# A change to a kernel

A Trainium2 kernel in Tile for eight cores. Each change is traced through the code before it is run; then its result is given, and at the end why.

## The inputs

From the reference program:

~~~python
kernel_name = 'mk_prb_d1_jaxref_r4_48e697'
_drawn_inputs = setup_float32
def setup_float32(seed: int=0):
    np.random.seed(seed)
    _w = jnp.asarray
    def _L0_attn_setup():
        import jax, jax.numpy as jnp
        import numpy as np
        B, N, D = (4, 1024, 256)
        H, F = (16, 128)
        HD = D // H
        key = jax.random.key(0)
        k1, k2, k3, k4, k5 = jax.random.split(key, 5)
        x = jax.random.normal(k1, (B, N, D), dtype=jnp.float32)
        W_qkv = jax.random.normal(k2, (3 * D, D), dtype=jnp.float32) * np.sqrt(2.0 / D)
        proj = jax.random.normal(k3, (H, HD, F), dtype=jnp.float32) / np.sqrt(HD)
        W_out = jax.random.normal(k4, (D, D), dtype=jnp.float32) * np.sqrt(2.0 / D)
        b_out = jnp.zeros((D,), dtype=jnp.float32)
        return {'x': x, 'W_qkv': W_qkv, 'proj': proj, 'W_out': W_out, 'b_out': b_out}
    _L0_attn_in = _L0_attn_setup()
    def _L0_ffn_setup():
        import jax, jax.numpy as jnp
        import numpy as np
        from jax import lax
        D = 256
        H = 1024
        E = 8
        TOPK = 2
        key = jax.random.key(0)
        ks = jax.random.split(key, 7)
        s = 0.02
        return {'x': jax.random.normal(ks[0], (2, 512, D), dtype=jnp.float32), 'W1': jax.random.normal(ks[1], (E, D, H), dtype=jnp.float32) * s, 'b1': jnp.zeros((E, H), dtype=jnp.float32), 'W2': jax.random.normal(ks[2], (E, H, D), dtype=jnp.float32) * s, 'b2': jnp.zeros((E, D), dtype=jnp.float32), 'Wr': jax.random.normal(ks[3], (D, E), dtype=jnp.float32) * s, 'br': jnp.zeros((E,), dtype=jnp.float32)}
    _L0_ffn_in = _L0_ffn_setup()
    _d = {'L0_attn_x': _L0_attn_in['x'], 'L0_attn_W_qkv': _L0_attn_in['W_qkv'], 'L0_attn_proj': _L0_attn_in['proj'], 'L0_attn_W_out': _L0_attn_in['W_out'], 'L0_attn_b_out': _L0_attn_in['b_out'], 'L0_ffn_W1': _L0_ffn_in['W1'], 'L0_ffn_b1': _L0_ffn_in['b1'], 'L0_ffn_W2': _L0_ffn_in['W2'], 'L0_ffn_b2': _L0_ffn_in['b2'], 'L0_ffn_Wr': _L0_ffn_in['Wr'], 'L0_ffn_br': _L0_ffn_in['br']}
    _x0 = _d['L0_attn_x']
    _d['L0_attn_x'] = jax.random.normal(jax.random.fold_in(jax.random.key(0), 1), (8, 512, 256), dtype=_x0.dtype)
    del _x0
    return _d
def setup_float32(seed=0):
    import zlib
    import numpy as np
    out = dict(_drawn_inputs(seed))
    spreads = {'L0_attn_b_out': (0.0, 0.1),
     'L0_ffn_b1': (0.0, 0.319),
     'L0_ffn_b2': (0.0, 0.1),
     'L0_ffn_br': (0.0, 0.1)}
    factors = {'L0_attn_proj': 3.951}
    for name, (base, spread) in spreads.items():
        noise = np.random.default_rng([zlib.crc32(name.encode()), seed]).standard_normal(out[name].shape)
        drawn = base * np.exp(spread * noise) if base else spread * noise
        out[name] = jnp.asarray(drawn.astype(out[name].dtype))
    for name, factor in factors.items():
        out[name] = (out[name] * factor).astype(out[name].dtype)
    return out
def setup_inputs():
    return {k: jnp.asarray(v).astype(jnp.bfloat16) for k, v in setup_float32(0).items()}
~~~

## The kernel

This version passes the check below.

~~~python
import numpy as np
import ml_dtypes
from concourse import mybir
import concourse.bass as bass
from concourse.libnrt import PhysicalAddress, get_dma_mask_from_physical, logical_to_physical_core_id
F32 = mybir.dt.float32
BF16 = mybir.dt.bfloat16
F16 = mybir.dt.float16
I32 = mybir.dt.int32
U32 = mybir.dt.uint32
ET = mybir.EngineType
AF = mybir.ActivationFunctionType
ALU = mybir.AluOpType
AX = mybir.AxisListType
ALLM = ("core_a", "core_b", "hbm")
NOSYNC = mybir.DependencyInfo(mybir.DependencyClass.NoSync, mybir.DependencyReason.SCHED_ONLY)
NB = 11
NX = 14
NS = 1536
ROW = 260
class InOrder:
    def __init__(self, tc, eng):
        self.tc, self.eng = tc, eng
    def __getattr__(self, name):
        call = getattr(self.eng, name)
        def run(*args, **kw):
            self.last = self.tc.keep_in_program_order(call(*args, **kw))
            return self.last
        return run
def input_shard_spec():
    return {"L0_attn_x": (ALLM, None, None)}
def kernel(tc, ins, outs):
    nc = tc.nc
    pe, dve, act, pool = (InOrder(tc, e) for e in (nc.tensor, nc.vector, nc.scalar, nc.gpsimd))
    out = outs[0]
    x_d = ins["L0_attn_x"]
    wqkv_d, proj_d = ins["L0_attn_W_qkv"], ins["L0_attn_proj"]
    wout_d, bout_d = ins["L0_attn_W_out"], ins["L0_attn_b_out"]
    w1_d, b1_d = ins["L0_ffn_W1"], ins["L0_ffn_b1"]
    w2_d, b2_d = ins["L0_ffn_W2"], ins["L0_ffn_b2"]
    wr_d, br_d = ins["L0_ffn_Wr"], ins["L0_ffn_br"]
    cb = np.zeros((128, 128 + 128 + 272 + 34), np.float32)
    cb[:, 0:128] = np.eye(128)
    cb[:, 128:256] = np.triu(np.ones((128, 128)), 1)
    bm = np.zeros((128, 4, 4, 17))
    for j in range(4):
        bm[32 * j:32 * j + 16, :, j, :] = 1.0
    cb[:, 256:528] = bm.reshape(128, 272)
    for c in range(4):
        for d in range(17):
            cb[32 * c + d, 528 + 17 * (c // 2) + d] = 1.0
    cb_d = nc.inline_tensor(cb.astype(ml_dtypes.bfloat16))
    it_d = nc.inline_tensor(np.broadcast_to(np.arange(512), (128, 512)).astype(np.float16))
    cf = np.zeros((128, 305), np.float32)
    cf[:, 0:128] = np.repeat(np.arange(16), 8)[None]
    cf[:, 128:136] = np.repeat(128 * np.arange(4), 2)[None]
    cf[:, 136:144] = 1025 + 64 * np.arange(8)
    cf[:, 144:152] = -1088 - 64 * np.arange(8)
    cf[:, 152:208] = np.tile(64.0 * np.arange(1, 8), 8)
    cf[:, 208:272] = np.tril(np.ones((8, 8)), -1).reshape(-1)
    cf[:, 272] = np.arange(128) // 8
    cf[:, 273:297] = np.stack([np.zeros(12), np.r_[np.arange(8), np.zeros(4)]], 1).reshape(-1)
    cf[:, 297:305] = np.arange(128)[:, None] % 8 == np.arange(8)[None]
    cf_d = nc.inline_tensor(cf)
    with tc.sbuf_pool(name="const", bufs=1) as cp, \
         tc.sbuf_pool(name="work", bufs=4) as wp, \
         tc.sbuf_pool(name="w1x", bufs=7) as xp, \
         tc.tile_pool(name="dram", bufs=1, space=bass.MemoryType.DRAM) as dp, \
         tc.psum_pool(name="phi", bufs=2) as pphi, \
         tc.psum_pool(name="mm", bufs=2) as pmm, \
         tc.psum_pool(name="acc", bufs=1) as pacc:
        warm = cp.tile([128, 512], BF16, name="warm")
        nc.gpsimd.memset(warm[:], 0.0)
        x_sb = cp.tile([128, 4, 256], BF16, name="x_sb")
        nc.sync.dma_start(out=x_sb[:], in_=x_d[0].rearrange("(i p) d -> p i d", p=128))
        cbs = cp.tile([128, 562], BF16, name="cbs")
        nc.scalar.dma_start(out=cbs[:], in_=cb_d[:, :])
        idn, triu, bmask = cbs[:, 0:128], cbs[:, 128:256], cbs[:, 256:528].rearrange("p (g f) -> p g f", g=4)
        wq_sb = cp.tile([128, 6, 256], BF16, name="wq_sb")
        wq_v = wqkv_d.rearrange("(r p) d -> p r d", p=128)
        nc.sync.dma_start(out=wq_sb[:], in_=wq_v)
        big = []
        def load(out, in_):
            d = nc.sync.dma_start(out=out, in_=in_)
            tc.keep_in_program_order(d)
            if len(big) > 1:
                tc.add_manual_dep(d.ins, big[-2].ins.name, mybir.DependencyInfo(mybir.DependencyClass.Sync, mybir.DependencyReason.DATA), reason="two in flight")
            big.append(d)
        wr_sb = cp.tile([128, 2, 8], BF16, name="wr_sb")
        nc.scalar.dma_start(out=wr_sb[:], in_=wr_d.rearrange("(c p) e -> p c e", p=128))
        br_sb = cp.tile([1, 8], BF16, name="br_sb")
        nc.scalar.dma_start(out=br_sb[:], in_=br_d[None, :])
        proj_sb = cp.tile([128, 4, 128], BF16, name="proj_sb")
        nc.gpsimd.memset(proj_sb[:], 0.0)
        cfs = cp.tile([128, 305], F32, name="cfs")
        nc.scalar.dma_start(out=cfs[:], in_=cf_d[:, :])
        pj = proj_d.rearrange("(g j) d f -> j d g f", j=4)
        for j in range(4):
            nc.sync.dma_start(out=proj_sb[32 * j:32 * j + 16, :, :], in_=pj[j])
        kv = cp.tile([128, 16, 32], BF16, name="kv")
        nc.gpsimd.memset(kv[:], 0.0)
        kvn = cp.tile([128, 16, 32], BF16, name="kvn")
        nc.gpsimd.memset(kvn[:], 0.0)
        p_bd = cp.tile([128, 4, 4, 32], BF16, name="p_bd")
        nc.gpsimd.memset(p_bd[:], 0.0)
        w1_sb = [cp.tile([128, 4, 2, 1024], BF16, name="w1_%d" % k, tag="w1_%d" % k) for k in range(2)]
        w2_sb = cp.tile([128, 8, 8, 256], BF16, name="w2_sb")
        for e in range(4):
            load(w1_sb[e // 4][:, e % 4], w1_d[e].rearrange("(c p) h -> p c h", p=128))
        b1_sb = cp.tile([64, 128], BF16, name="b1_sb")
        nc.sync.dma_start(out=b1_sb[:], in_=b1_d.rearrange("e (m p) -> (e m) p", p=128))
        iotat = cp.tile([128, 512], F16, name="iotat")
        nc.sync.dma_start(out=iotat[:], in_=it_d[:, :])
        wo_sb = cp.tile([128, 2, 256], BF16, name="wo_sb")
        nc.sync.dma_start(out=wo_sb[:], in_=wout_d.rearrange("(r p) d -> p r d", p=128))
        bb_sb = cp.tile([9, 256], BF16, name="bb_sb")
        nc.sync.dma_start(out=bb_sb[0:8, :], in_=b2_d[:, :])
        nc.sync.dma_start(out=bb_sb[8:9, :], in_=bout_d[None, :])
        for e in range(4, 8):
            load(w1_sb[e // 4][:, e % 4], w1_d[e].rearrange("(c p) h -> p c h", p=128))
        for e in range(8):
            load(w2_sb[:, e], w2_d[e].rearrange("(m p) d -> p m d", p=128))
        xg_t = dp.tile([NS, ROW], BF16, name="xg_d")
        xg_d = xg_t[:, :]
        zero = cp.tile([128, ROW], BF16, name="zero")
        nc.gpsimd.memset(zero[:], 0.0)
        mhalf = cp.tile([128, 4, 1], F32, name="mhalf")
        nc.gpsimd.memset(mhalf[:], -0.5)
        wt = cp.tile([128, 2, 2, 16, 32], BF16, name="wt")
        nc.vector.memset(wt[:], 0.0)
        vext = cp.tile([128, 4, 16, 32], BF16, name="vext")
        nc.vector.memset(vext[:], 0.0)
        nc.vector.memset(vext[:, :, :, 16:17], 1.0)
        vneg = cp.tile([128, 4, 16, 32], BF16, name="vneg")
        nc.gpsimd.memset(vneg[:], 0.0)
        onesq = cp.tile([128, 128], BF16, name="onesq")
        nc.gpsimd.memset(onesq[:], 1.0)
        wcat = cp.tile([128, 4, 9], BF16, name="wcat")
        nc.gpsimd.memset(wcat[:], 1.0)
        kvw = pacc.tile([128, 1024], F32, name="kvw", tag="acc")
        def keep_warm(n):
            for _ in range(n):
                pe.matmul(kvw[:, 512:1024], lhsT=warm[:, 0:128], rhs=warm[:], start=True, stop=True)
        keep_warm(7)
        gl = cp.tile([1, 1], BF16, name="gl")
        qkT = cp.tile([128, 2, 4, 512], BF16, name="qkT")
        wkv = cp.tile([128, 2, 512], BF16, name="wkv")
        def wtrans(r0):
            tp = pmm.tile([128, 2, 2, 128], BF16, name="tp", tag="mm")
            for r in range(2):
                for c in range(2):
                    pe.transpose(out=tp[:, c, r, :], in_=wq_sb[:, r0 + r, c * 128:(c + 1) * 128], identity=idn)
            return tp
        tk = wtrans(2)
        for c in range(2):
            act.copy(wt[:, c, 1, :, 0:16], tk[:, c].rearrange("p r (h d) -> p (r h) d", d=16))
        act.copy(wkv[:, :, 0:256], tk[:].rearrange("p c r f -> p c (r f)"))
        tq = wtrans(0)
        for c in range(2):
            act.copy(wt[:, c, 0, :, 0:16], tq[:, c].rearrange("p r (h d) -> p (r h) d", d=16))
        keep_warm(5)
        tv = wtrans(4)
        act.copy(wkv[:, :, 256:512], tv[:].rearrange("p c r f -> p c (r f)"))
        br4 = cp.tile([1, 4, 8], BF16, name="br4")
        pool.tensor_copy(br4[:], br_sb[:].rearrange("o (i e) -> o i e", i=1).to_broadcast([1, 4, 8]))
        mv = cp.tile([128, 4, 2], F32, name="mv")
        for i in range(4):
            st = wp.tile([128, 6], F32, name="st")
            nc.vector.bn_stats(out=st[:], in_=x_sb[:, i, :])
            nc.vector.bn_aggr(out=mv[:, i, :], in_=st[:])
        rstd = cp.tile([128, 4, 1], F32, name="rstd")
        nc.vector.tensor_scalar(out=rstd[:], in0=mv[:, :, 1:2], scalar1=1e-5, scalar2=None, op0=ALU.add)
        pw = nc.gpsimd.tensor_tensor(out=rstd[:], in0=rstd[:], in1=mhalf[:], op=ALU.pow)
        zf = nc.gpsimd.dma_start(out=xg_d.rearrange("(b p) r -> p b r", p=128), in_=zero[:].rearrange("p (o r) -> p o r", o=1).to_broadcast([128, NS // 128, ROW]))
        tc.add_manual_dep(zf.ins, pw.ins.name, NOSYNC, reason="the loads come first")
        pid_i = cp.tile([128, 8], I32, name="pid_i")
        pay = cp.tile([128, 4, 2, ROW], BF16, name="pay")
        xn = [pay[:, i, 0, 0:256] for i in range(4)]
        for i in range(4):
            dve.tensor_scalar(out=xn[i], in0=x_sb[:, i, :], scalar1=mv[:, i, 0:1],
                              scalar2=rstd[:, i, :], op0=ALU.subtract, op1=ALU.mult)
        for i in range(4):
            pool.tensor_copy(pay[:, i, 1, 0:256], xn[i])
        pool.tensor_copy(pay[:, :, :, 256], cfs[:, 128:136].rearrange("p (i c) -> p i c", i=4))
        pool.iota(pid_i[:], pattern=[[0, 8]], base=0, channel_multiplier=1)
        pool.tensor_copy(pay[:, :, :, 258], pid_i[:].rearrange("p (i c) -> p i c", i=4))
        xnT = cp.tile([128, 2, 512], BF16, name="xnT")
        tp = pmm.tile([128, 2, 512], BF16, name="tp", tag="mm")
        for i in range(4):
            for c in range(2):
                pe.transpose(out=tp[:, c, i * 128:(i + 1) * 128], in_=xn[i][:, c * 128:(c + 1) * 128], identity=idn)
        dve.tensor_copy(xnT[:, 0, :], tp[:, 0, :])
        act.copy(xnT[:, 1, :], tp[:, 1, :])
        keep_warm(2)
        def proj_mm(ps, qk, g):
            for c in range(2):
                pe.matmul(ps, lhsT=wt[:, c, qk, 4 * g:4 * g + 4, :].rearrange("p h d -> p (h d)"), rhs=xnT[:, c, :], start=(c == 0), stop=(c == 1))
        def qk_proj(qk, g, copy=act.copy):
            ps = pmm.tile([128, 512], F32, name="ps", tag="mm")
            proj_mm(ps[:], qk, g)
            copy(qkT[:, qk, g, :], ps[:])
        def nat_proj(lo, dst, ip, copy=act.copy):
            ps = pmm.tile([128, 2, 256], F32, name="ps", tag="mm")
            for ii in range(2):
                i = 2 * ip + ii
                for c in range(2):
                    pe.matmul(ps[:, ii, :], lhsT=xnT[:, c, i * 128:(i + 1) * 128], rhs=wkv[:, c, lo:lo + 256], start=(c == 0), stop=(c == 1))
            copy(dst[:, 2 * ip:2 * ip + 2, :, 0:16].rearrange("p i h d -> p (i h) d"), ps[:].rearrange("p i (h d) -> p (i h) d", d=16))
        units = []
        def phi_mm(u):
            ps = pphi.tile([128, 2, 512], F32, name="pb", tag="phi")
            if u < 8:
                g, jp = divmod(u, 2)
                for i in range(4):
                    for jj in range(2):
                        j = 2 * jp + jj
                        pe.matmul(ps[:, jj, i * 128:(i + 1) * 128], lhsT=qkT[32 * j:32 * j + 32, 1, g, i * 128:(i + 1) * 128], rhs=proj_sb[32 * j:32 * j + 32, g, :],
                                  start=True, stop=True, tile_position=(32 * j, 0))
            else:
                g, jp = divmod(u - 8, 2)
                for jj in range(2):
                    j = 2 * jp + jj
                    pe.matmul(ps[:, jj, :], lhsT=proj_sb[32 * j:32 * j + 32, g, :], rhs=qkT[32 * j:32 * j + 32, 0, g, :], start=True, stop=True, tile_position=(32 * j, 0))
            units.append((ps, wp.tile([128, 2, 512], BF16, name="e"), wp.tile([128, 2, 512], BF16, name="t")))
        def clamp(u, on_act=False):
            ps, e, t = units[u]
            if on_act:
                act.activation(t[:], ps[:], AF.Relu, scale=-1.0)
            else:
                dve.tensor_scalar(out=t[:], in0=ps[:], scalar1=0.0, scalar2=None, op0=ALU.min)
        def expo(u, neg=False):
            act.activation(units[u][1][:], units[u][2][:], AF.Exp, scale=-1.0 if neg else 1.0)
        first = set((b, c) for b in range(2) for c in range(4))
        def kv_mm(u, neg=False):
            g, jp = divmod(u, 2)
            _, e, t = units[u]
            for w, vv in ((t, vext if neg else vneg), (e, vext)):
                for ih in range(2):
                    for c in range(4):
                        jj, i = c // 2, 2 * ih + c % 2
                        pe.matmul(kvw[32 * c:32 * c + 32, u * 128:(u + 1) * 128], lhsT=vv[:, i, 4 * g + 2 * jp + jj, :], rhs=w[:, jj, i * 128:(i + 1) * 128],
                                  start=((u // 4, c) in first), stop=False, skip_group_check=True, tile_position=(0, 32 * c))
                        first.discard((u // 4, c))
        ats = {}
        attT = cp.tile([128, 8, 512], BF16, name="attT")
        def at_mm(u, copy):
            g, jp = divmod(u - 8, 2)
            _, e, t = units[u]
            at = pmm.tile([128, 512], F32, name="at", tag="mm")
            for jj in range(2):
                pe.matmul(at[64 * jj:64 * jj + 32, :], lhsT=p_bd[:, g, 2 * jp + jj, :], rhs=qkT[:, 0, g, :], start=True, stop=False, skip_group_check=True, tile_position=(0, 64 * jj))
            for jj in range(2):
                hd = 4 * g + 2 * jp + jj
                pe.matmul(at[64 * jj:64 * jj + 32, :], lhsT=kvn[:, hd, :], rhs=t[:, jj, :], start=False, stop=True, skip_group_check=True, tile_position=(0, 64 * jj))
                pe.matmul(at[64 * jj + 32:64 * jj + 64, :], lhsT=kv[:, hd, :], rhs=e[:, jj, :], start=True, stop=True, skip_group_check=True, tile_position=(0, 64 * jj + 32))
            copy(attT[:, u - 8, :], at[:])
        def tok(i):
            ats[i] = pmm.tile([128, 512], F32, name="at", tag="mm")
            for u in range(8):
                pe.matmul(ats[i][:, 34 * u:34 * u + 34], lhsT=attT[:, u, i * 128:(i + 1) * 128], rhs=cbs[:, 528:562], start=(u == 0), stop=(u == 7), skip_group_check=True)
        def norm(i):
            at = ats[i][:, 0:272].rearrange("p (h d) -> p h d", d=17)
            z = wp.tile([128, 16, 1], F32, name="z")
            dve.tensor_scalar(out=z[:], in0=at[:, :, 16:17], scalar1=1e-8, scalar2=None, op0=ALU.add)
            dve.reciprocal(z[:], z[:])
            an = wp.tile([128, 16, 16], BF16, name="an")
            dve.tensor_tensor(out=an[:], in0=at[:, :, 0:16], in1=z[:].to_broadcast([128, 16, 16]), op=ALU.mult)
            ats[i] = (ats[i], an)
        def fin_t(i):
            atb, an = ats[i]
            tp = atb[:, 272:400].bitcast(BF16).rearrange("p (c t) -> p c t", c=2)
            for c in range(2):
                pe.transpose(out=tp[:, c, :], in_=an[:].rearrange("p h d -> p (h d)")[:, c * 128:(c + 1) * 128], identity=idn)
            anT = wp.tile([128, 2, 128], BF16, name="anT")
            act.copy(anT[:], tp)
            ats[i] = anT
        def fin_o(i):
            for c in range(2):
                pe.matmul(acc[:, i, :], lhsT=ats[i][:, c, :], rhs=woT[:, c, :], start=False, stop=False, skip_group_check=True)
            pe.matmul(acc[:, i, :], lhsT=wT[:, i, :], rhs=bb_sb[:], start=False, stop=False, skip_group_check=True)
        lg = pmm.tile([128, 4, 8], F32, name="lg", tag="mm")
        pe.matmul(lg[:].rearrange("p i e -> p (i e)"), lhsT=onesq[0:1, :], rhs=br4[:].rearrange("o i e -> o (i e)"), start=True, stop=False, skip_group_check=True)
        for i in range(4):
            for c in range(2):
                pe.matmul(lg[:, i, :], lhsT=xnT[:, c, i * 128:(i + 1) * 128], rhs=wr_sb[:, c, :], start=False, stop=(c == 1), skip_group_check=True)
        kps = pphi.tile([128, 2, 512], F32, name="pb", tag="phi")
        for g in range(2):
            proj_mm(kps[:, g, :], 1, g)
        lgs = cp.tile([128, 4, 8], F32, name="lgs")
        dve.tensor_copy(lgs[:], lg[:])
        mx = cp.tile([128, 4, 8], F32, name="mx")
        for i in range(4):
            dve.max(out=mx[:, i, :], in_=lgs[:, i, :])
        mask = cp.tile([128, 4, 8], BF16, name="mask")
        dve.tensor_tensor(out=mask[:], in0=lgs[:], in1=mx[:, :, 1:2].to_broadcast([128, 4, 8]), op=ALU.is_ge)
        ew = cp.tile([128, 4, 8], F32, name="ew")
        dve.tensor_tensor(out=ew[:], in0=lgs[:], in1=mx[:, :, 0:1].to_broadcast([128, 4, 8]), op=ALU.subtract)
        act.copy(qkT[:, 1, 0, :], kps[:, 0, :])
        act.activation(ew[:], ew[:], AF.Exp)
        act.copy(qkT[:, 1, 1, :], kps[:, 1, :])
        pp = pmm.tile([128, 5, 8], F32, name="pp", tag="mm")
        pe.matmul(pp[:, 0:4, :].rearrange("p i e -> p (i e)"), lhsT=triu, rhs=mask[:].rearrange("p i e -> p (i e)"), start=True, stop=False, skip_group_check=True)
        for i in range(4):
            for k in range(i + 1, 5):
                pe.matmul(pp[:, k, :], lhsT=onesq[:], rhs=mask[:, i, :], start=False, stop=(i == k - 1), skip_group_check=True)
        keep_warm(2)
        phi_mm(0)
        phi_mm(1)
        clamp(0, True)
        clamp(1, True)
        pos = cp.tile([128, 5, 8], F32, name="pos")
        dve.tensor_copy(pos[:], pp[:])
        cnt = pos[:, 4, :]
        dve.tensor_tensor(out=ew[:], in0=ew[:], in1=mask[:], op=ALU.mult)
        ov = cp.tile([128, 8, 7], F32, name="ov")
        dve.tensor_tensor(out=ov[:], in0=cnt.rearrange("p (e o) -> p e o", o=1).to_broadcast([128, 8, 7]), in1=cfs[:, 152:208].rearrange("p (e k) -> p e k", k=7), op=ALU.is_gt)
        pb = cp.tile([128, 4, 8], F32, name="posb")
        dve.tensor_tensor(out=pb[:], in0=pos[:, 0:4, :], in1=cfs[:, 136:144].rearrange("p (o e) -> p o e", o=1).to_broadcast([128, 4, 8]), op=ALU.add)
        pm = cp.tile([128, 4, 8], F32, name="pm")
        dve.scalar_tensor_tensor(out=pm[:], in0=pos[:, 0:4, :], scalar=64.0, in1=mask[:], op0=ALU.is_ge, op1=ALU.mult)
        exi = cp.tile([128, 1, 8], F32, name="exi")
        dve.reduce_sum(out=exi[:, 0, :], in_=ov[:], axis=AX.X)
        tot = cp.tile([128, 1], F32, name="tot")
        dve.reduce_sum(out=tot[:], in_=cnt, axis=AX.X)
        nf = cp.tile([128, 1], F32, name="nf")
        fit = cp.tile([128, 1], F32, name="fit")
        nfi = cp.tile([1, 1], I32, name="nfi")
        sm = cp.tile([128, 4, 1], F32, name="sm")
        dve.reduce_sum(out=sm[:], in_=ew[:], axis=AX.X)
        dve.tensor_tensor(out=pb[:], in0=pb[:], in1=mask[:], op=ALU.mult)
        ovm = cp.tile([128, 8, 8], F32, name="ovm")
        dve.tensor_tensor(out=ovm[:], in0=exi[:].to_broadcast([128, 8, 8]), in1=cfs[:, 208:272].rearrange("p (e f) -> p e f", e=8), op=ALU.mult)
        dve.reciprocal(sm[:], sm[:])
        ex = cp.tile([128, 8, 1], F32, name="ex")
        dve.reduce_sum(out=ex[:], in_=ovm[:], axis=AX.X)
        dl = cp.tile([128, 1, 8], F32, name="dl")
        dve.scalar_tensor_tensor(out=dl[:, 0, :], in0=ex[:, :, 0], scalar=64.0, in1=cfs[:, 144:152], op0=ALU.mult, op1=ALU.add)
        wgt = cp.tile([128, 4, 8], F32, name="wgt")
        dve.tensor_tensor(out=wgt[:], in0=ew[:], in1=sm[:].to_broadcast([128, 4, 8]), op=ALU.mult)
        sk = cp.tile([128, 4, 8], F32, name="sk")
        dve.tensor_tensor(out=sk[:], in0=pm[:], in1=dl[:].to_broadcast([128, 4, 8]), op=ALU.mult)
        dve.tensor_tensor(out=exi[:, 0, :], in0=exi[:, 0, :], in1=ex[:, :, 0], op=ALU.add)
        dve.tensor_tensor(out=sk[:], in0=sk[:], in1=pb[:], op=ALU.add)
        pool.tensor_scalar(out=nf[:], in0=tot[:], scalar1=1024.0, scalar2=None, op0=ALU.is_le)
        pool.tensor_scalar(out=fit[:], in0=exi[:, 0, 7:8], scalar1=float(NX), scalar2=None, op0=ALU.is_le)
        pool.tensor_tensor(out=nf[:], in0=nf[:], in1=fit[:], op=ALU.mult)
        pool.tensor_copy(nfi[:], nf[0:1, :])
        dve.tensor_copy(wcat[:, :, 0:8], wgt[:])
        sl = cp.tile([128, 4, 8], F32, name="sl")
        for i in range(4):
            dve.max(out=sl[:, i, :], in_=sk[:, i, :])
        w2c = cp.tile([128, 4, 2], F32, name="w2c")
        wcs = [cp.tile([128, 4, 8], F32, name="wc%d" % c) for c in range(2)]
        for c in range(2):
            dve.tensor_tensor(out=wcs[c][:], in0=sk[:], in1=sl[:, :, c:c + 1].to_broadcast([128, 4, 8]), op=ALU.is_equal)
        idx = cp.tile([128, 4, 2], U32, name="idx")
        dve.tensor_scalar(out=idx[:], in0=sl[:, :, 0:2], scalar1=-1.0, scalar2=None, op0=ALU.add)
        for c in range(2):
            dve.tensor_tensor(out=wcs[c][:], in0=wcs[c][:], in1=wgt[:], op=ALU.mult)
        for c in range(2):
            dve.reduce_sum(out=w2c[:, :, c:c + 1], in_=wcs[c][:], axis=AX.X)
        bl = cp.tile([128, 16, 8], F32, name="bl")
        dve.tensor_tensor(out=bl[:], in0=exi[:].to_broadcast([128, 16, 8]),
                          in1=cfs[:, 0:128].rearrange("p (k e) -> p k e", e=8), op=ALU.is_le)
        dve.tensor_scalar(out=pay[:, :, :, 257], in0=w2c[:], scalar1=nf[:], scalar2=None, op0=ALU.mult)
        dve.scalar_tensor_tensor(out=pay[:, :, :, 259], in0=w2c[:], scalar=nf[:], in1=pay[:, :, :, 257], op0=ALU.mult, op1=ALU.subtract)
        scat = []
        for i in range(4):
            for c in range(2):
                sc = pool.indirect_dma_start(out=xg_d, out_offset=bass.IndirectOffsetOnAxis(ap=idx[:, i, c:c + 1], axis=0),
                                             in_=pay[:, i, c, :], in_offset=None, bounds_check=NS - 1, oob_is_err=False)
                for o in scat:
                    tc.declare_no_dep(sc.ins, o.ins, reason="the scatters write different rows")
                scat.append(sc)
        ei = cp.tile([128, 16, 1], F32, name="ei")
        dve.reduce_sum(out=ei[:], in_=bl[:], axis=AX.X)
        eint = cp.tile([1, 16], I32, name="eint")
        dve.tensor_scalar(out=eint[:], in0=ei[0:1, :, 0], scalar1=7.0, scalar2=None, op0=ALU.min)
        xg = cp.tile([128, NB, ROW], BF16, name="xg")
        eall = cp.tile([128, 12, 2], F32, name="eall")
        pool.tensor_copy(eall[:].rearrange("p b s -> p (b s)"), cfs[:, 273:297])
        pool.tensor_copy(eall[:, 0:8, 0], ei[:, 0:8, 0])
        pool.tensor_copy(eall[:, 8:12, :].rearrange("p b s -> p (b s)"), ei[:, 8:16, 0])
        rb1 = cp.tile([64, 24, 1], F32, name="rb1")
        pool.tensor_scalar(out=rb1[:, :, 0], in0=eall[0:64].rearrange("p b s -> p (b s)"), scalar1=cfs[0:64, 272:273], scalar2=None, op0=ALU.is_equal)
        rb = cp.tile([64, 24, 8], BF16, name="rb")
        pool.tensor_tensor(out=rb[:], in0=rb1[:].to_broadcast([64, 24, 8]), in1=cfs[0:64, 297:305].rearrange("p (o m) -> p o m", o=1).to_broadcast([64, 24, 8]), op=ALU.mult)
        for lo, row, p0, p1 in ((0, 0, 0, 64), (0, 1024, 64, 128), (4, 256, 0, 64), (4, 1280, 64, 128), (8, 512, 0, 128)):
            n = min(4, NB - lo)
            ld = pool.dma_start(out=xg[p0:p1, lo:lo + n, :], in_=xg_d[row:row + n * (p1 - p0), :].rearrange("(b p) r -> p b r", p=p1 - p0))
            for sc in scat:
                tc.add_manual_dep(ld.ins, sc.ins.name, mybir.DependencyInfo(mybir.DependencyClass.Sync, mybir.DependencyReason.DATA), reason="scattered rows")
        tokw = cp.tile([128, NB, 2], F32, name="tokw")
        xgT = cp.tile([128, NB, 2, 128], BF16, name="xgT")
        def gather(lo, hi, copy):
            gt = pmm.tile([128, 4, 2, 128], BF16, name="gt", tag="mm")
            for b in range(lo, hi):
                for c in range(2):
                    pe.transpose(out=gt[:, b - lo, c, :], in_=xg[:, b, c * 128:(c + 1) * 128], identity=idn)
            copy(xgT[:, lo:hi], gt[:, 0:hi - lo])
            pool.tensor_tensor(out=tokw[:, lo:hi, :], in0=xg[:, lo:hi, 256:258], in1=xg[:, lo:hi, 258:260], op=ALU.add)
        qk_proj(1, 2)
        expo(0, True)
        phi_mm(2)
        clamp(2)
        nat_proj(256, vext, 0)
        phi_mm(3)
        clamp(3)
        nat_proj(256, vext, 1)
        expo(1, True)
        expo(2)
        qk_proj(1, 3)
        expo(3)
        dve.tensor_scalar(out=vneg[:, :, :, 0:17].rearrange("p i h d -> p (i h) d"), in0=vext[:, :, :, 0:17].rearrange("p i h d -> p (i h) d"), scalar1=-1.0, scalar2=None, op0=ALU.mult)
        keep_warm(2)
        kv_mm(0, True)
        phi_mm(4)
        clamp(4)
        kv_mm(1, True)
        qk_proj(0, 0)
        expo(4)
        phi_mm(5)
        clamp(5)
        kv_mm(2)
        G = cp.tile([128, 2, 272], BF16, name="G")
        gps = []
        for c in range(2):
            gps.append(pmm.tile([128, 272], F32, name="gps", tag="mm"))
            for i in range(4):
                pe.matmul(gps[c][:].rearrange("p (h d) -> p h d", d=17), lhsT=xn[i][:, c * 128:(c + 1) * 128], rhs=vext[:, i, :, 0:17], start=(i == 0), stop=(i == 3))
        expo(5)
        phi_mm(6)
        clamp(6)
        for c in range(2):
            dve.tensor_copy(G[:, c, :], gps[c][:])
        kv_mm(3)
        qk_proj(0, 1)
        expo(6)
        phi_mm(7)
        clamp(7)
        kv_mm(4)
        m_ps = pmm.tile([128, 4, 68], F32, name="m_ps", tag="mm")
        for g in range(4):
            for c in range(2):
                pe.matmul(m_ps[:, g, :], lhsT=wt[:, c, 1, 4 * g:4 * g + 4, :].rearrange("p h d -> p (h d)"), rhs=G[:, c, 68 * g:68 * g + 68], start=(c == 0), stop=(c == 1))
        projT = cp.tile([128, 4, 128], BF16, name="projT")
        tp = pmm.tile([128, 4, 128], BF16, name="tp", tag="mm")
        for g in range(4):
            pe.transpose(out=tp[:, g, :], in_=proj_sb[:, g, :], identity=idn)
        expo(7)
        phi_mm(8)
        clamp(8)
        m_bd = cp.tile([128, 4, 68], BF16, name="m_bd")
        dve.tensor_tensor(out=m_bd[:], in0=m_ps[:], in1=bmask, op=ALU.mult)
        dve.tensor_copy(projT[:], tp[:])
        kv_mm(5)
        qk_proj(0, 2)
        expo(8)
        kvT = cp.tile([128, 1024], BF16, name="kvT")
        phi_mm(9)
        clamp(9)
        kv_mm(6)
        act.copy(kvT[:, 0:512], kvw[:, 0:512])
        qk_proj(0, 3)
        bps = pmm.tile([128, 192], F32, name="bps", tag="mm")
        pe.matmul(bps[:], lhsT=b1_sb[:], rhs=rb[:].rearrange("p k m -> p (k m)"), start=True, stop=True)
        bx = cp.tile([128, 12, 2, 8], F32, name="bx")
        expo(9)
        phi_mm(10)
        clamp(10)
        dve.tensor_copy(bx[:].rearrange("p b s m -> p (b s m)"), bps[:])
        kv_mm(7)
        act.copy(kvT[:, 512:1024], kvw[:, 512:1024])
        expo(10)
        phi_mm(11)
        kvf = pmm.tile([128, 272], F32, name="kvf", tag="mm")
        for g in range(4):
            pe.matmul(kvf[:, 68 * g:68 * g + 68], lhsT=proj_sb[:, g, :], rhs=m_bd[:, g, :], start=(g == 0), stop=False, skip_group_check=True)
        for u in range(8):
            pe.matmul(kvf[:, 34 * u:34 * u + 34], lhsT=kvT[:, u * 128:(u + 1) * 128], rhs=cbs[:, 528:562], start=False, stop=True, skip_group_check=True)
        kvf3 = kvf[:].rearrange("p (h d) -> p h d", d=17)
        dve.tensor_copy(kv[:, :, 0:17], kvf3)
        act.activation(kvn[:, :, 0:17], kvf3, AF.Copy, scale=-1.0)
        p_ps = pmm.tile([128, 16, 17], F32, name="p_ps", tag="mm")
        for g in range(4):
            pe.matmul(p_ps[:, 4 * g:4 * g + 4, :], lhsT=projT[:, g, :], rhs=kv[:, 4 * g:4 * g + 4, 0:17], start=True, stop=True)
        keep_warm(0)
        gather(0, 4, act.copy)
        dve.tensor_tensor(out=p_bd[:, :, :, 0:17].rearrange("p g j d -> p (g j) d"), in0=p_ps[:], in1=bmask.rearrange("p g (j d) -> p (g j) d", d=17), op=ALU.mult)
        clamp(11)
        expo(11)
        at_mm(8, act.copy)
        ok = nc.values_load(nfi[0:1, 0:1], engines=[ET.PE, ET.DVE, ET.Activation, ET.Pool, ET.SP], min_val=0, max_val=1)
        phi_mm(12)
        clamp(12)
        expo(12)
        at_mm(9, dve.tensor_copy)
        phi_mm(13)
        clamp(13)
        expo(13)
        at_mm(10, act.copy)
        phi_mm(14)
        clamp(14)
        expo(14)
        at_mm(11, dve.tensor_copy)
        phi_mm(15)
        clamp(15)
        expo(15)
        act.activation(gl[:], warm[0:1, 0:1], AF.Gelu)
        at_mm(12, dve.tensor_copy)
        acc = pacc.tile([128, 4, 256], F32, name="acc_ps", tag="acc")
        for i in range(2):
            pe.matmul(acc[:, 2 * i:2 * i + 2, :].rearrange("p i d -> p (i d)"), lhsT=idn, rhs=x_sb[:, 2 * i:2 * i + 2, :].rearrange("p i d -> p (i d)"),
                      start=True, stop=False, skip_group_check=True)
        woT = cp.tile([128, 2, 256], BF16, name="woT")
        wT = cp.tile([9, 4, 128], BF16, name="wT")
        def misc_t():
            tp = pmm.tile([128, 1024], BF16, name="tp", tag="mm")
            for r in range(2):
                for c in range(2):
                    pe.transpose(out=tp[:, c * 256 + r * 128:c * 256 + (r + 1) * 128], in_=wo_sb[:, r, c * 128:(c + 1) * 128], identity=idn)
            for i in range(4):
                pe.transpose(out=tp[0:9, 512 + i * 128:512 + (i + 1) * 128], in_=wcat[:, i, :], identity=idn)
            dve.tensor_copy(woT[:].rearrange("p c d -> p (c d)"), tp[:, 0:512])
            dve.tensor_copy(wT[:].rearrange("p i t -> p (i t)"), tp[0:9, 512:1024])
        w1x, w2x = [], {}
        for k in range(NX):
            w1x.append(xp.tile([128, 2, 1024], BF16, name="w1x"))
            rg = nc.values_load(eint[0:1, k:k + 1], engines=[ET.SP], min_val=0, max_val=7)
            load(w1x[k][:], w1_d[bass.ds(rg, 1)].rearrange("o (c p) h -> p (o c) h", p=128))
            if k > 8 and k % 2:
                w2x[k] = wp.tile([128, 8, 256], BF16, name="w2x", bufs=3)
                load(w2x[k][:], w2_d[bass.ds(rg, 1)].rearrange("o (m p) d -> p (o m) d", p=128))
        def pieces(b):
            return (("x", b), ("e", b)) if b < 8 else (("x", 2 * b - 8), ("x", 2 * b - 7))
        regs = {}
        def ffn1(b):
            hp = wp.tile([128, 8, 128], BF16, name="hp", tag="t")
            ps = pphi.tile([128, 8, 128], F32, name="pb", tag="phi")
            for s, (kind, k) in reversed(list(enumerate(pieces(b)))):
                w1 = w1_sb[k // 4][:, k % 4] if kind == "e" else w1x[k][:]
                for m in range(8):
                    for c in range(2):
                        pe.matmul(ps[:, m, 64 * s:64 * s + 64], lhsT=w1[:, c, m * 128:(m + 1) * 128], rhs=xgT[:, b, c, 64 * s:64 * s + 64], start=(c == 0), stop=(c == 1))
            dve.tensor_tensor(out=hp[:].rearrange("p m (s t) -> p m s t", s=2), in0=ps[:].rearrange("p m (s t) -> p m s t", s=2),
                              in1=bx[:, b].rearrange("p s (m o) -> p m s o", o=1).to_broadcast([128, 8, 2, 64]), op=ALU.add)
            with tc.issue_after(pe.last.ins):
                k = pieces(b)[0][1]
                regs[k] = nc.values_load(eint[0:1, k:k + 1], engines=[ET.PE], min_val=0, max_val=7)
            return hp
        def gelu(hp):
            hT = wp.tile([128, 8, 128], BF16, name="hT", tag="e")
            act.activation(hT[:], hp[:], AF.Gelu)
            return hT
        def ffn2(b, hT):
            S = wp.tile([128, 512], F16, name="S")
            pool.tensor_scalar(out=S[:], in0=iotat[:], scalar1=tokw[:, b, 0:1], scalar2=tokw[:, b, 1:2], op0=ALU.is_equal, op1=ALU.mult)
            py = pmm.tile([128, 256], F32, name="py", tag="mm")
            for m in range(8):
                for s, (kind, k) in enumerate(pieces(b)):
                    if kind == "e":
                        rw = w2_sb[:, k, m, :]
                    elif s == 0:
                        rw = w2_sb[:, bass.ds(regs[k], 1), m, :].rearrange("p o f -> p (o f)")
                    else:
                        rw = w2x[k][:, m, :]
                    pe.matmul(py[64 * s:64 * s + 64, :], lhsT=hT[:, m, 64 * s:64 * s + 64], rhs=rw, start=(m == 0), stop=(m == 7), tile_position=(0, 64 * s))
            y = wp.tile([128, 256], BF16, name="y")
            act.copy(y[:], py[:])
            return S, y
        def comb(S, y, last):
            for i in range(4):
                pe.matmul(acc[:, i, :], lhsT=S[:, i * 128:(i + 1) * 128], rhs=y[:], start=False, stop=last, skip_group_check=True)
        hs, sy = {}, {}
        for b in range(NB + 3):
            if b == 3:
                with tc.If(ok == 0):
                    y = wp.tile([128, 256], BF16, name="y")
                    py = pmm.tile([128, 256], F32, name="py", tag="mm")
                    hT = wp.tile([128, 8, 128], BF16, name="hT", tag="e")
                    hp = wp.tile([128, 8, 128], BF16, name="hp", tag="t")
                    ps = pphi.tile([128, 8, 128], F32, name="pb", tag="phi")
                    for k in range(2):
                        with tc.For_i(0, 4) as e:
                            with tc.For_i(0, 4) as i:
                                for mm in range(8):
                                    for c in range(2):
                                        nc.tensor.matmul(ps[:, mm, :], lhsT=w1_sb[k][:, bass.ds(e, 1), c, mm * 128:(mm + 1) * 128].rearrange("p o h -> p (o h)"),
                                                         rhs=xnT[:, c, bass.ds(i * 128, 128)], start=(c == 0), stop=(c == 1))
                                nc.vector.tensor_tensor(out=hp[:], in0=ps[:], in1=bx[:, bass.ds(e + 4 * k, 1), 1, :].rearrange("p o m -> p m o").to_broadcast([128, 8, 128]), op=ALU.add)
                                nc.scalar.activation(hT[:], hp[:], AF.Gelu)
                                for mm in range(8):
                                    nc.tensor.matmul(py[:], lhsT=hT[:, mm, :], rhs=w2_sb[:, bass.ds(e + 4 * k, 1), mm, :].rearrange("p o d -> p (o d)"), start=(mm == 0), stop=(mm == 7))
                                nc.vector.tensor_scalar(out=y[:], in0=py[:], scalar1=wgt[:, bass.ds(i, 1), bass.ds(e + 4 * k, 1)].rearrange("p o q -> p (o q)"), scalar2=None, op0=ALU.mult)
                                nc.tensor.matmul(acc[:, bass.ds(i, 1), :].rearrange("p o d -> p (o d)"), lhsT=idn, rhs=y[:], start=False, stop=False, skip_group_check=True)
            if b < NB:
                hs[b] = ffn1(b)
            if b == 0:
                at_mm(13, dve.tensor_copy)
            elif b == 1:
                at_mm(14, dve.tensor_copy)
                gather(4, 8, act.copy)
            elif b == 2:
                at_mm(15, dve.tensor_copy)
            if 3 <= b <= 6:
                if b > 3:
                    fin_t(b - 4)
                tok(b - 3)
                norm(b - 3)
            if b == 7:
                fin_t(3)
                gather(8, NB, dve.tensor_copy)
            if 5 <= b <= 8:
                fin_o(b - 5)
            if b < NB:
                hs[b] = gelu(hs[b])
            if b == 3:
                every = cp.tile([128, 8, 1024], BF16, name="every", tag="w1_0")
            if 7 <= b < 11:
                dve.memset(every[:, 2 * b - 14:2 * b - 12], 0.0)
            if 0 <= b - 2 < NB:
                sy[b - 2] = ffn2(b - 2, hs.pop(b - 2))
            if b == 2:
                misc_t()
            if b >= 3:
                comb(*sy.pop(b - 3), b - 3 == NB - 1)
        mine = [cp.tile([128, 2, 256], BF16, name="mine%d" % hf) for hf in range(2)]
        cps = [[copy(mine[hf][:, i, :], acc[:, 2 * hf + i, :]) for i in range(2)] for hf, copy in ((0, dve.tensor_copy), (1, act.copy))]
        for d in cps[0]:
            for a in cps[1]:
                tc.declare_no_dep(a.ins, d.ins, reason="they read different banks")
        with tc.collective(replica_groups=[list(range(8))], shared_outs=[every[:]], sems=2) as cc:
            for arm in tc.SwitchCoreId([ET.Pool], n=256):
                rank = arm.logical % 8
                root = arm.logical - rank
                phys = [logical_to_physical_core_id(root + r, arm.node_id_4) for r in range(8)]
                dst = PhysicalAddress.from_phys(phys[0])
                masks = [get_dma_mask_from_physical(p, phys[0]) for p in phys]
                for hf in range(2):
                    sl = slice(512 * hf, 512 * hf + 512)
                    if rank:
                        cc.remote_dma(every[:, rank, sl], mine[hf][:].rearrange("p i d -> p (i d)"), remote_sem=cc.sems[hf],
                                      pid=dst.pnc, routing_id=arm.pa.rid, dma_engine_mask=masks[rank])
                if rank == 0:
                    cc.wait_entry_barrier(synchronizes=[])
                    for hf in range(2):
                        tot = sum(bin(m).count("1") for m in masks[1:])
                        cc.wait_inc(cc.sems[hf], tot, acquire=[every[:, 1:8, 512 * hf:512 * hf + 512]])
        for i in range(4):
            nc.sync.dma_start(out=out[0, i * 128:(i + 1) * 128, :], in_=mine[i // 2][:, i % 2, :])
        for i in range(4):
            eng = nc.sync if i % 2 else nc.scalar
            eng.dma_start(out=out[1:8, i * 128:(i + 1) * 128, :].rearrange("r p d -> p r d"), in_=every[:, 1:8, i * 256:(i + 1) * 256])
~~~

## The check

Each version is built for the chip and then run in the instruction-level simulator with its race detector on. The run must end, and the outputs must be finite and agree with the reference within bounds. A version can fail by a data race, a semaphore race, a deadlock, NaN or inf, wrong values, a read of memory that it has not written, or a refusal by the build. The simulator fills memory that was never written with NaN and refuses most reads of bytes that still belong to an earlier tile. Tile gives a tile its slot at its first write; tiles of one tag take their slots in the order in which the code first writes them, while other ready work may be reordered; a deadlock over slots is found when the kernel is built. The race detector takes semaphore waits and drains, with what follows from them, as order. Queue order serves between TensorE's matmuls and transposes, except in the row-tile case below; on another engine it does not order a compute instruction's write after an earlier compute instruction's read, whatever the distance. It also counts as data races, when nothing orders them, two engines on one PSUM bank and 32-partition quadrant, reads included; two matmuls from different row tiles of one tiling mode into one bank and quadrant; and two Pool instructions in which different Q7 cores both read or both write the same 16 partitions, the cores being counted from each operand's start partition. A wait on an engine's compute instruction covers its earlier compute instructions. Most reads of SBUF or PSUM bytes last written under another tensor's name are refused, padding included.

## Change 1, to the kernel above

~~~diff
--- before.py
+++ after.py
@@ -189,8 +189,8 @@
         for i in range(4):
             for c in range(2):
                 pe.transpose(out=tp[:, c, i * 128:(i + 1) * 128], in_=xn[i][:, c * 128:(c + 1) * 128], identity=idn)
-        dve.tensor_copy(xnT[:, 0, :], tp[:, 0, :])
-        act.copy(xnT[:, 1, :], tp[:, 1, :])
+        cps = [dve.tensor_copy(xnT[:, 0, :], tp[:, 0, :]), act.copy(xnT[:, 1, :], tp[:, 1, :])]
+        tc.declare_no_dep(cps[1].ins, cps[0].ins, reason='two halves')
         keep_warm(2)
         def proj_mm(ps, qk, g):
             for c in range(2):
@@ -430,9 +430,9 @@
                 pe.matmul(gps[c][:].rearrange("p (h d) -> p h d", d=17), lhsT=xn[i][:, c * 128:(c + 1) * 128], rhs=vext[:, i, :, 0:17], start=(i == 0), stop=(i == 3))
         expo(5)
         phi_mm(6)
-        clamp(6)
         for c in range(2):
             dve.tensor_copy(G[:, c, :], gps[c][:])
+        clamp(6)
         kv_mm(3)
         qk_proj(0, 1)
         expo(6)
@@ -449,10 +449,10 @@
             pe.transpose(out=tp[:, g, :], in_=proj_sb[:, g, :], identity=idn)
         expo(7)
         phi_mm(8)
-        clamp(8)
         m_bd = cp.tile([128, 4, 68], BF16, name="m_bd")
         dve.tensor_tensor(out=m_bd[:], in0=m_ps[:], in1=bmask, op=ALU.mult)
         dve.tensor_copy(projT[:], tp[:])
+        clamp(8)
         kv_mm(5)
         qk_proj(0, 2)
         expo(8)
~~~

### Trace

1. The diff, hunk by hunk.
   - Hunk 1: the two evacuations of the transposed activations (DVE for `tp[:, 0, :]`, ACT for `tp[:, 1, :]`) are put in a list `cps`. `tc.declare_no_dep(cps[1].ins, cps[0].ins, ...)` is added. It touches the PSUM tile `tp` (tag `mm`) and the SBUF tile `xnT`.
   - Hunk 2: `clamp(6)` moves behind the two DVE copies `G[:, c, :]` from `gps[c]`. It touches tag `phi`, tag `t` and two `mm` slots.
   - Hunk 3: `clamp(8)` moves behind `m_bd` and the `projT` copy. It touches the same tags.

2. Hunk 1, names. `run` in `InOrder` returns `self.last`, the result of `keep_in_program_order`. The passing code uses such results the same way: `sc.ins`, `a.ins` and `d.ins` come from these wrappers. `cps` is reassigned near the end, before its own use there, so no stale value is read.

3. Hunk 1, the SBUF side. `xnT` is `[128, 2, 512]` BF16. DVE writes bytes 0 to 1023 of each partition and ACT writes bytes 1024 to 2047. The bytes are disjoint, and the PE reads of `xnT` still depend on both writers, since only the pair's mutual edge is declared away.

4. Hunk 1, the PSUM side. `tp = pmm.tile([128, 2, 512], BF16, ...)` holds 2 * 512 * 2 = 2048 bytes per partition. PSUM tiles are padded to one bank, and a bank is 2 KiB, so the tile is exactly one bank. `tp[:, 0, :]` is its first 1024 bytes and `tp[:, 1, :]` its last 1024 bytes. Both halves span partitions 0 to 127, so all four quadrants are shared.

5. Does a read against a read matter? The Trainium skill's PSUM page says two engines on one bank and quadrant at once raise a collision, ScalarE read with VectorE read included, even at disjoint columns. The check counts it too: "two engines on one PSUM bank and 32-partition quadrant, reads included". "Two halves" of one bank are therefore no protection.

6. Is there another order between the two copies?
   - The DVE copy needs the transposes of `c = 0`, and DVE's own earlier work (`xn[3]`).
   - The ACT copy needs the transposes of `c = 1`, and ACT's own earlier work, ending in the `wkv[:, :, 256:512]` copy.
   - All eight transposes write this bank, ending at `i = 3, c = 1`. Both copies wait for PE, and nothing makes ACT wait for DVE after that.
   - The next joint consumers are the PE matmuls on `xnT`, which follow both copies, so they order neither against the other.
   - Before the change, Tile's same-bank tracking made ACT wait for DVE. The declaration removes exactly that edge, so the two reads are unordered.

7. Is the similar declaration at the end comparable? `acc` is `[128, 4, 256]` F32, 4096 bytes, two banks. `mine[0]` reads `acc[:, 0:2]` (bytes 0 to 2047) and `mine[1]` reads bytes 2048 to 4095. Those are different banks, so that declaration holds where the new one does not.

8. Hunk 2, could moving `clamp(6)` hang? DVE now runs the G copies first. They wait for the `gps` matmuls, which precede `phi_mm(6)` on PE and read `xn` and `vext`, both complete from earlier work. `clamp(6)` then waits for `phi_mm(6)`. `kv_mm(3)`, next on PE, reads units 3 only. `qk_proj(0, 1)` needs an `mm` slot, freed by the first G copy. `expo(6)` follows `clamp(6)` on data. Tag `t` has four slots: unit 6 takes unit 2's, last read by `kv_mm(2)`, issued earlier. No cycle forms.

9. Hunk 3, the same question. `m_bd` waits for `m_ps` matmuls, which need `G`, written in hunk 2's DVE order well before. `projT` waits for the four transposes. All precede `phi_mm(8)` on PE. `phi_mm(8)` takes the slot of unit 6, released after `clamp(6)`, already past. Unit 8's `t` slot is unit 4's, read by `kv_mm(4)` before `m_ps`. `qk_proj(0, 2)` gets the slot of `m_ps` after `m_bd`. Each wait points backwards in the code.

10. Weighing. Hunks 2 and 3 only reorder DVE work whose inputs and slots are ready. Hunk 1 leaves a VectorE read and a ScalarE read of one bank and all four quadrants unordered on every schedule, released by the same PE transposes. The values would probably still be right in program terms, so the first failure expected is the race detector naming a PSUM bank conflict between the two `tp` copies.

Verdict before the run: it fails with a data race (chance of passing: 4 in 100).

### Result

The version failed with a data race.

~~~text
concourse.bass_interp.WorkerRaceCondition: Worker process crashed during simulation: 1 (exit code 1), 2 (exit code 1), 3 (exit code 1), 4 (exit code 1), 5 (exit code 1), 6 (exit code 1), 7 (exit code 1), 8 (exit code 1)
Worker 1 raised bass_rust.PsumBankConflict: PSUM bank conflict (core 0): Activation READ(tp_257) and the earlier DVE READ(tp_257) both use PSUM bank 5, partitions 0-31, and nothing orders them: the earlier instruction is DVE instruction #17 and engine Activation is only synchronized with DVE instructions through #16. Two engines may not access one 2048-byte PSUM bank within the same 32-partition quadrant at the same time, reads included and whether or not their bytes overlap (here partitions 0-127 on DVE and 0-127 on Activation): the bank is one single-ported RAM per partition and the hardware [cut]
Prior Instruction I-266 : DVE TensorCopy wait:S[PE_88]>=32 out=[dt.bfloat16@xnT_256_set:[[1024, 128], [1, 512]]] in=[dt.bfloat16@tp_257_set:[[1024, 128], [1, 512]]]  update:S[DVE_88]++1 layer=timed_kernel
Current Instruction I-267 : ACT TensorCopy wait:S[PE_88]>=32 out=[dt.bfloat16@xnT_256_set+512:[[1024, 128], [1, 512]]] in=[dt.bfloat16@tp_257_set+512:[[1024, 128], [1, 512]]]  update:S[Activation_88]++1 layer=timed_kernel
Prior Instruction Traceback:
File "kernel.py", line 192, in kernel
cps = [dve.tensor_copy(xnT[:, 0, :], tp[:, 0, :]), act.copy(xnT[:, 1, :], tp[:, 1, :])]
File "kernel.py", line 27, in run
self.last = self.tc.keep_in_program_order(call(*args, **kw))
~~~

## Trying a fix

Step 6 found it: Activation I-267 and DVE I-266 read halves of `tp_257` in bank 5, and ACT is synchronized with DVE only through #16, not #17. The reads need separate banks. One `mm` tile per `c` supplies them, leaves them free of each other, and needs no declaration.

~~~diff
--- before.py
+++ after.py
@@ -186,10 +186,10 @@
         pool.tensor_copy(pay[:, :, :, 258], pid_i[:].rearrange("p (i c) -> p i c", i=4))
         xnT = cp.tile([128, 2, 512], BF16, name="xnT")
-        tp = pmm.tile([128, 2, 512], BF16, name="tp", tag="mm")
+        tp = [pmm.tile([128, 512], BF16, name="tp", tag="mm") for c in range(2)]
         for i in range(4):
             for c in range(2):
-                pe.transpose(out=tp[:, c, i * 128:(i + 1) * 128], in_=xn[i][:, c * 128:(c + 1) * 128], identity=idn)
-        cps = [dve.tensor_copy(xnT[:, 0, :], tp[:, 0, :]), act.copy(xnT[:, 1, :], tp[:, 1, :])]
-        tc.declare_no_dep(cps[1].ins, cps[0].ins, reason='two halves')
+                pe.transpose(out=tp[c][:, i * 128:(i + 1) * 128], in_=xn[i][:, c * 128:(c + 1) * 128], identity=idn)
+        dve.tensor_copy(xnT[:, 0, :], tp[0][:])
+        act.copy(xnT[:, 1, :], tp[1][:])
         keep_warm(2)
         def proj_mm(ps, qk, g):
~~~

The copies now read different banks, so no order between them is needed. Both `mm` slots are held at once; they come free after the `wtrans` copies, earlier on ACT, and `lg` and `pp` follow once the new copies are done. PSUM stays at eight banks: four `phi`, two `mm`, two `acc`. The shift of later `mm` tiles between slots is a small risk, and a fault in hunks 2 or 3 could still show, though their waits point backwards. Chance of passing: 92 in 100.

The patched version passed the check.

The run confirms that one bank per `c` clears the conflict without the declaration; it was not run on a chip. The patch cures the fault and keeps the two copies free of each other. The reads did not strictly need separate banks, as the fix said: an order between them would also do, and the kernel before the change had one. It gives up the declaration line and a spare `mm` slot: the first `lg` matmul, which needs no `xnT`, now waits for one of the copies. Hunks 2 and 3 passed with it; no run tested either alone.

## Why change 1 failed

The deciding rule is in the check and in the Trainium skill's PSUM page: two engines may not access one bank and quadrant at once, reads included, whatever the bytes. In the passing kernel the same two copies stood without the declaration, and Tile's same-bank tracking ordered them.

A run on a chip would be harmed if the reads overlap in time: the skill page measured ScalarE-read with VectorE-read collisions returning wrong data and status 1004.

The trace in hindsight. The forecast before the first run was right, and steps 4 to 6 decided it. Step 7 recounts correctly: `acc` is 4 * 256 * 4 = 4096 bytes, two halves of 2048.

Steps 8 and 9 closed the moved `clamp(6)` and `clamp(8)` as harmless. The failing version was built, so its slots do not deadlock with the moves in place; its run stopped at the two copies and tests them no further. The patched version keeps both moves and passes the check, so they pass there. The "probably still be right" on values in step 10 was a guess, tested by no run; the skill page reports that colliding readers mostly get wrong data on a chip.

To carry over. When `declare_no_dep` is put between two engines' accesses to one PSUM tile, compute the byte range of each access and check that they fall in different 2 KiB banks or different quadrants, unless something else orders the two; unordered accesses to disjoint halves of one bank in the same quadrant can still collide, even when both are reads.
